# A change to a kernel

A Trainium2 kernel in raw Bass. Each change is traced through the code before it is run; then its result is given, and at the end why.

## The inputs

From the reference program:

~~~python
kernel_name = 'mk_decoder_postln_d1_seqx_r4_b80d73'
~~~

The reference program's inputs, by name, type and shape:

~~~text
x: float32 [2, 1024, 256]
ctx_1024: float32 [2, 64, 256]
mask_BxS2_ik0: int32 [2, 64]
L0_attn_qkv_w: float32 [768, 256]
L0_attn_qkv_b: float32 [768]
L0_attn_out_w: float32 [256, 256]
L0_attn_out_b: float32 [256]
L0_xattn_Wq: float32 [256, 256]
L0_xattn_Wk: float32 [256, 256]
L0_xattn_Wv: float32 [256, 256]
L0_xattn_Wo: float32 [256, 256]
L0_ffn_router_w: float32 [256, 16]
L0_ffn_router_b: float32 [16]
L0_ffn_w1: float32 [16, 256, 512]
L0_ffn_b1: float32 [16, 512]
L0_ffn_w2: float32 [16, 512, 256]
L0_ffn_b2: float32 [16, 256]
~~~

## The kernel

This version passes the check below. Parts that the changes do not touch are left out, as marked.

~~~python
from contextlib import ExitStack
import concourse.bass as bass
from concourse import mybir
from concourse.alu_op_type import AluOpType as ALU
F32 = mybir.dt.float32
F32R = mybir.dt.float32r
I32 = mybir.dt.int32
U32 = mybir.dt.uint32
ACT = mybir.ActivationFunctionType
AX = mybir.AxisListType
ds = bass.ds
P = 128
B, S, D = 2, 1024, 256
KD = D // P
NT = B * S // P
# ... lines 16 to 23 left out
E, K, I = 16, 4, 512
KI = I // P
CAP = B * S
SLOT = 256
RW = D + 2 * E
YW = D + E
YP = P + E
HOME = D + E
TOKENS = B * S
LEAST = (TOKENS * K) // SLOT
PAIRS_LEAST = LEAST // 2
PAIRS_MOST = (LEAST + E) // 2
NSTEP = 2 * PAIRS_MOST
EPS = 1e-5
NEG = -10000.0
HIDDEN = NEG * 4.0
POOL_SETUP = 30
TABLE_STEPS = 36
LOWEST, TAKEN = -3.0e38, -2.0e38
PAD = 8 - K
KEEP_OK, BV_OK, AL_OK, WVO_OK, VO_OK, TURNED_OK, KT_OK, SETUP_DVE = 2, 4, 5, 6, 8, 15, 17, 20
RAMP = 4
UNROLLED = 8
BIAS = 2
# ... lines 48 to 54 stand in the diff
    return 1 - k if isinstance(k, int) and k < 2 else k
def is_causal(t):
    return isinstance(t, int) and B <= t < 2 * B
def freed(t):
    return t + 1
def upto(t, ahead):
    return min(t + ahead, NT - 1) if isinstance(t, int) else t + ahead
def query_bank(t):
    return 6 if isinstance(t, int) and t < 2 else 4
def score_bank(t, p):
    return 4 if isinstance(t, int) and t == 0 else 2 * p
def at(fn, t, *more):
    return fn(t, t % 2, t // 2, *more)
def pipeline(eng, n, stages, ramp=None, ramp_steps=0, ending=None, unrolled=0, written=0, drain=True):
    depth = max(skew for skew, _ in stages)
    first = max(depth + depth % 2 + 2, unrolled)
    pairs = (n - first - written) // 2
    def static(t):
        for skew, fn in ramp if t < ramp_steps else ending if ending and t > n else stages:
            if 0 <= t - skew < n:
                fn(t - skew, (t - skew) % 2, (t - skew) // 2)
    for t in range(first):
        static(t)
    if pairs > 0:
        with eng.Fori(first // 2, first // 2 + pairs) as i:
            for q in range(2):
                for skew, fn in stages:
                    par = (q - skew) % 2
                    half = (q - skew - par) // 2
                    fn(i * 2 + (q - skew), par, i + half)
    for t in range(first + 2 * max(pairs, 0), n + depth if drain else n + 1):
        static(t)
def pipeline_upto(eng, more, stages, closing={}, begin=EARLY_STEPS):
    depth = max(skew for skew, _ in stages)
    first = EARLY_STEPS + depth + depth % 2 + 2
    for t in range(first):
        for skew, fn in stages:
            if t - skew >= begin:
                fn(t - skew, (t - skew) % 2, (t - skew) // 2)
    with eng.Fori(first // 2, PAIRS_MOST) as i:
        with eng.If(i < more + PAIRS_LEAST):
            for q in range(2):
                for skew, fn in stages:
                    par = (q - skew) % 2
                    fn(i * 2 + (q - skew), par, i + (q - skew - par) // 2)
    for q in range(depth):
        for skew, fn in stages:
            if q < skew:
                par = (q - skew) % 2
                closing.get((fn, skew - q), fn)(more * 2 + (2 * PAIRS_LEAST + q - skew), par, more + (PAIRS_LEAST + (q - skew - par) // 2))
def decoder_layer(nc, x, ctx, mask, qkv_w, qkv_b, out_w, out_b, wq, wk, wv, wo,
# ... lines 106 to 112 left out
    with ExitStack() as stack:
# ... lines 114 to 122 left out
        ps = stack.enter_context(nc.psum_tensor("ps", [P, 8, 512], F32))
# ... lines 124 to 150 left out
        column = sb("column", [P, P])
# ... lines 152 to 155 left out
        early = ExitStack()
        def sbe(name, shape, dt=F32):
            return sb(name, shape, dt, early)
# ... lines 159 to 227 left out
        early.close()
# ... lines 229 to 253 left out
        home_on = sbl("home_on", [P, 2, 2, E + 1])
        home_row = sbl("home_row", [P, 2, 2], U32)
# ... lines 256 to 269 left out
        chosen = sbl("chosen", [P, 2, NT, P], F32R)
        away = sbl("away", [P, 2, NT])
# ... lines 272 to 288 left out
        passed = sem("passed")
# ... lines 290 to 296 left out
        t1 = count("t1"); x1c = count("x1c")
# ... lines 298 to 308 left out
        tb = sem("tb"); tb_ps = sem("tb_ps"); tb_dve = sem("tb_dve"); b1_ok = sem("b1_ok")
# ... lines 310 to 313 left out
        hh = count("hh"); hl = count("hl"); yps = count("yps"); yok = count("yok")
        st_y = [[sem(f"st_y{p}{c}") for c in range(2)] for p in range(2)]
        hh_part = sem("hh_part"); hl_part = sem("hl_part"); yok_part = sem("yok_part")
        hm = count("hm"); hmon = count("hmon"); hmrow = count("hmrow")
        yhh = sem("yhh"); yll = sem("yll"); odd_ok = sem("odd_ok"); sh_in = sem("sh_in"); sh_pe = sem("sh_pe"); sh_act = sem("sh_act"); ld_sum = sem("ld_sum")
        pair_in = [sem(f"pair_in{m}") for m in range(NT // 2)]
        odd_in = [sem(f"odd_in{m}") for m in range(NT // 4)]
        pe_sum = sem("pe_sum"); ebns = sem("ebns"); ebna = sem("ebna"); evar = sem("evar"); erst = sem("erst"); shift_ok = sem("shift_ok"); eb = sem("eb"); eo = sem("eo")
# ... lines 322 to 332 left out
        def store_tiles(q, half, src, a, size):
            q.dma_start(half[a * P:(a + size) * P, :].rearrange("(a p) d -> p a d", p=P), src[:, a:a + size, 0:D]).then_inc(ld_sum, 16)
# ... lines 335 to 337 left out
        def _(sp):
# ... lines 339 to 349 left out
            sp.dma_start(rb[:], router_b.rearrange("(o e) -> o e", o=1).broadcast_to([P, E])).then_inc(ld_r, 16)
            for kc in range(KD):
                sp.dma_start(rw[:, kc], router_w[kc * P:(kc + 1) * P, :]).then_inc(ld_r, 16)
            for s in names:
                sp.sem_inc(s, BIAS)
            for s in (w1h, w1l, w2h, w2l, gtl, hh, hl, hmon):
                sp.sem_inc(s, EARLY_STEPS)
# ... lines 357 to 359 left out
            with sp.Fori(0, E * CAP // (4 * SLOT)) as i:
                sp.dma_start(xg_dram[ds(i * (4 * SLOT), 4 * SLOT), :].rearrange("(g p c) d -> p g c d", g=4, p=P),
                             zeros[:].unsqueeze(1).broadcast_to([P, 4, SLOT // P, RW])).then_inc(ld_zero, 16)
# ... lines 363 to 428 left out
            more = sp.value_load(more_pairs[0:1, 0:1], min_val=0, max_val=PAIRS_MOST - PAIRS_LEAST)
            pipeline_upto(sp, more, [(0, load_step), (1, load_down_step)])
            def load_even(m):
                sp.dma_start(total[:, 2 * m:2 * m + 2], sums[0][m * 2 * P:(m + 1) * 2 * P, :].rearrange("(a p) d -> p a d", p=P)).then_inc(pair_in[m], 16)
            for c in range(2):
                sp.wait_ge(st_y[1][c], more * 16 + 16 * (PAIRS_LEAST - 1))
            for m in range(NT // 4):
                sp.dma_start(total2[:, 4 * m:4 * m + 4], sums[1][m * 4 * P:(m + 1) * 4 * P, :].rearrange("(a p) d -> p a d", p=P)).then_inc(odd_in[m], 16)
            for c in range(2):
                sp.wait_ge(st_y[0][c], more * 16 + 16 * PAIRS_LEAST)
# ... lines 439 to 445 left out
        def _(pool):
# ... lines 447 to 477 left out
            pool.tensor_copy(column[:], column_i[:]).then_inc(c_pool, 1)
# ... lines 479 to 495 left out
            for b in range(B):
                pool.tensor_copy(hide_r[:, b], hide[:, b].unsqueeze(1).broadcast_to([P, KD * HPT, SK])).then_inc(mask_ok, 1)
            pool.wait_ge(c_dve, VO_OK)
            for t in range(NT // 2):
                pool.wait_ge(xT_ps, t + 1)
                pool.tensor_tensor(x_all[:, 2 * t:2 * t + 2, 0:D], x_all[:, 2 * t:2 * t + 2, 0:D], vo[:].unsqueeze(1).broadcast_to([P, 2, D]), ALU.add).then_inc(xres, 1)
# ... lines 502 to 507 left out
            for b in range(B):
                for hc in range(KD):
                    for r in range(2):
                        rows = slice(r * HALF, (r + 1) * HALF)
                        for kb, part in ((kb_h, kt_h), (kb_l, kt_l)):
                            kv = kv_step(pool.tensor_tensor(kb[rows, b * KD + hc], f(part[rows, hc, b * SK:(b + 1) * SK]).unsqueeze(1).broadcast_to([HALF, HPT, SK]),
                                                            blk[rows, r * HPT:(r + 1) * HPT].unsqueeze(2).broadcast_to([HALF, HPT, SK]), ALU.mult), kv)
                for a in range(2):
                    rows = slice(a * SK, (a + 1) * SK)
# ... lines 517 to 519 left out
            def root(t, p, k):
                pool.wait_ge(bna, done(t))
                pool.sem_inc(passed, 1)
# ... lines 523 to 525 left out
            pipeline(pool, NT, [(0, root)])
# ... lines 527 to 540 left out
            def ready(t):
# ... lines 542 to 544 left out
                pool.sem_inc(passed, 1)
            def dispatch(t, p, k):
                ready(t)
                for r in range(K):
                    send(t, p, k, r)
            def dispatch_half(t, p, k):
                ready(t)
                for r in range(K // 2):
                    send(t, p, k, r)
            def dispatch_other(t, p, k):
                for r in range(K // 2, K):
                    send(t, p, k, r)
            def dispatch_first(t, p, k):
                ready(t)
                send(t, p, k, 0)
            def dispatch_rest(t, p, k):
                for r in range(1, K):
                    send(t, p, k, r)
            steady = [(1, causal), (3, root2), (4, dispatch)]
            ending = [(4, dispatch_half), (3, root2), (4, dispatch_other)]
            closing = [(4, dispatch_first), (3, root2), (4, dispatch_rest)]
            pool.wait_ge(ld_zero, 16 * (E * CAP // (4 * SLOT) + 2))
            for t in range(NT + 4):
# ... lines 568 to 583 stand in the diff
                        in_=yb1[:, t, c] if early else yb[:, p, c], in_offset=None, compute_op=ALU.add).then_inc(st_y[p][c], 16)
# ... lines 585 to 593 stand in the diff
                    else:
                        pool.wait_ge(yok, done(t))
                    pool.sem_inc(passed, 1)
                    pool.indirect_dma_start(
                        out=sums[p], out_offset=bass.IndirectOffsetOnAxis(ap=home_row[:, p, c:c + 1], axis=0),
                        in_=yb[:, p, c], in_offset=None, compute_op=ALU.add).then_inc(st_y[p][c], 16)
            pool.wait_ge(tb, 1)
            more = pool.value_load(more_pairs[0:1, 0:1], min_val=0, max_val=PAIRS_MOST - PAIRS_LEAST)
            pipeline_upto(pool, more, [(3, results)], closing={(results, 2): results_halved, (results, 1): no_results}, begin=0)
            for m in range(NT // 2):
                pool.wait_ge(evar, m + 1)
                if m >= 2:
                    pool.wait_ge(eo, 2 * m - 2)
                pool.tensor_tensor(trstd[:, m % 2], tve[:, m % 2], mhalf[:].broadcast_to([P, 2]), ALU.pow).then_inc(erst, 1)
        @block.tensor
        def _(pe):
            def turn(bank, w):
                for kc in range(KD):
                    for ko in range(KD):
                        mm = pe.transpose(ps[:, bank, kc * D + ko * P:kc * D + (ko + 1) * P],
# ... lines 614 to 623 left out
            def values(t):
# ... lines 625 to 628 left out
                for a in range(2):
                    rows = slice((2 * t + a) * P, (2 * t + a + 1) * P)
# ... lines 631 to 745 left out
                    mm = pe.transpose(ps[:, 4 + kt // 4, (kt % 4) * P:(kt % 4 + 1) * P],
                                      prob[:, p, kt * P:(kt + 1) * P], ident[:])
                mm.then_inc(tp, 1)
            def attend(t, p, k):
                pe.wait_ge(ptl, done(t))
                pe.wait_ge(pth, done(t))
                pe.wait_ge(x1c, freed(t))
                b = t // TPB
                for kt in range(TPB):
                    mm = mm3(pe, ps[:, 7, 0:D], pT_h[:, kt], pT_l[:, kt],
                             v_h[:, ds(b * TPB + kt, 1), :].rearrange("p a d -> p (a d)"),
                             v_l[:, ds(b * TPB + kt, 1), :].rearrange("p a d -> p (a d)"), kt == 0, kt == TPB - 1)
                mm.then_inc(o_ps, 1)
            def turn_x1(t, p, k):
                pe.wait_ge(x1, done(t))
                pe.wait_ge(res, done(upto(t, 1)))
                for kc in range(KD):
                    mm = pe.transpose(ps[:, 7, D + kc * P:D + (kc + 1) * P], xs[:, p, kc * P:(kc + 1) * P], ident[:])
                mm.then_inc(t1, 1)
            def cquery(t, p, k):
                if not (isinstance(t, int) and t < 2):
                    cquery_of(t, p, k)
                if isinstance(t, int) and t == 2:
                    turn_x1(NT - 1, (NT - 1) % 2, (NT - 1) // 2)
            def cquery_of(t, p, k):
                pe.wait_ge(cql, freed(t) + 1)
                bank = query_bank(t)
                for oc in range(KD):
                    for ic in range(KD):
                        mm = pe.matmul(ps[:, bank, oc * P:(oc + 1) * P], wqT[:, ic, oc * P:(oc + 1) * P],
                                       x1T[:, ic, ds(p * S + tile_of(k) * P, P)], start=ic == 0, stop=ic == KD - 1)
                mm.then_inc(cq_ps, 1)
            def cscores(t, p, k):
                if not (isinstance(t, int) and t < 2):
                    cscores_of(t, p, k)
            def cscores_of(t, p, k):
                if isinstance(t, int) and is_causal(t - 1):
                    pe.wait_ge(first_ok, t - B)
                else:
                    pe.wait_ge(csub, freed(t) + 1)
                for r in range(2):
                    rows = slice(r * HALF, (r + 1) * HALF)
                    pe.matmul(ps[:, r], ones_r[rows], hide_r[rows, p].rearrange("p h k -> p (h k)"), start=True, stop=False)
                pe.wait_ge(cqc, done(t))
                pe.wait_ge(cql, done(t))
                for hc in range(KD):
                    for q, kb in ((cq_h, kb_h), (cq_h, kb_l), (cq_l, kb_h)):
                        for r in range(2):
                            rows = slice(r * HALF, (r + 1) * HALF)
# ... lines 795 to 797 left out
            def cturn_p(t, p, k):
# ... lines 799 to 809 left out
            def cattend_first(t, p, k):
# ... lines 811 to 814 left out
            def cattend_rest(t, p, k):
# ... lines 816 to 819 left out
            def turn_o(t, p, k):
# ... lines 821 to 826 left out
            def turn_shares(half):
                pe.wait_ge(sh_in, half + 1)
                for a in range(2):
                    mm = pe.transpose(ps[:, 0, (half * 2 + a) * P:(half * 2 + a + 1) * P], shares[:, half, a], ident[:])
                mm.then_inc(sh_pe, 1)
            def bias_sums(half):
                pe.wait_ge(sh_act, 2)
                for a in range(2):
                    for i in range(4):
                        rows = slice(2 * E * i, 2 * E * (i + 1))
                        m = i // 2 * (NT // 4) + half * 2 + i % 2
                        mm = pe.matmul(ps[:, m, a * D:(a + 1) * D], shT[rows, half * 2 + a], b2s[rows], start=a == 0, stop=False, skip_group_check=True)
                mm.then_inc(eb, 1)
            def project(t, p, k):
                pe.wait_ge(coca, done(t))
                if isinstance(t, int) and t == 0:
                    pe.wait_ge(x1c, done(NT - 1))
# ... lines 844 to 852 left out
            def positions(t, p, k):
                pe.wait_ge(lmk, done(t))
                pe.wait_ge(lcar, freed(t) + 1)
                pe.wait_ge(coc, done(upto(t, 1)))
                pe.matmul(ps[:, 6, D:D + E], tri_r[:], mk[:, p], start=True, stop=True)
                pe.matmul(ps[:, 6, D + E:D + 2 * E], ones_r[:], mk[:, p], start=True, stop=True).then_inc(pos_ps, 1)
            def last_scores(t, p, k):
                scores(t, p, k)
                if isinstance(t, int) and t == NT - 1:
                    pe.wait_ge(kv_ok, B * (4 * KD + 4))
                    pe.wait_ge(mask_ok, 4 + B)
                    cquery_of(0, 0, 0)
            def last_turn_x1(t, p, k):
                if isinstance(t, int) and t == NT - 2:
                    cscores_of(1, 1, 0)
                if not (isinstance(t, int) and t == NT - 1):
                    turn_x1(t, p, k)
                if isinstance(t, int) and t == NT - 3:
                    cquery_of(1, 1, 0)
                    cscores_of(0, 0, 0)
# ... lines 873 to 880 stand in the diff
                    pe.wait_ge(b1_gel, 1)
                else:
                    pe.wait_ge(gth, done(t - 1))
                for c in range(2):
                    for kc in range(KD):
                        mm = pe.transpose(ps[:, 4, kc * SLOT + c * P:kc * SLOT + (c + 1) * P],
                                          xg[:, p, c, kc * P:(kc + 1) * P], ident[:])
                mm.then_inc(gt, 1)
            def up_early(t, p, k, half):
                if half == 0:
                    pe.wait_ge(gth, done(t))
                    pe.wait_ge(f_w1[p], 16 * k + 16)
                    if t == 0:
                        pe.wait_ge(csub, done(NT - 1))
                    elif t == 1:
                        pe.wait_ge(cpc, done(NT - 1))
                    else:
                        pe.wait_ge(gel, done(t - 2))
                for j in range(half * KI // 2, (half + 1) * KI // 2):
                    for kc in range(KD):
                        mm = pe.matmul(ps[:, 2 * p + half, (j % 2) * SLOT:(j % 2 + 1) * SLOT], w1f[:, p, kc, j * P:(j + 1) * P], gT1[:, p, kc],
                                       start=kc == 0, stop=kc == KD - 1)
                if half == 1:
                    mm.then_inc(hps, 1)
            def down_early(t, p, k, c):
                if c == 0:
# ... lines 907 to 910 left out
                    else:
                        pe.wait_ge(yok, done(t - 1))
# ... lines 913 to 922 left out
            def turn_table():
                pe.wait_ge(tb_dve, TABLE_STEPS)
# ... lines 925 to 935 left out
            at(cturn_p, NT - 1)
            at(turn_early, 0)
            at(turn_o, NT - 2)
            at(up_early, 0, 0)
            at(positions, NT - 3)
            at(project, NT - 2)
            at(cattend_first, NT - 1)
            at(turn_early, 1)
            at(cattend_rest, NT - 1)
            at(up_early, 0, 1)
            at(turn_o, NT - 1)
            at(up_early, 1, 0)
            at(positions, NT - 2)
            at(project, NT - 1)
# ... lines 950 to 952 left out
            at(positions, NT - 1)
# ... lines 954 to 980 left out
            def up(t, p, k):
# ... lines 982 to 987 left out
                if isinstance(t, int) and t == EARLY_STEPS + 1:
                    pe.wait_ge(gth, done(EARLY_STEPS - 1))
                    pe.wait_ge(yok, done(EARLY_STEPS - 1))
# ... lines 991 to 996 left out
            def down(t, p, k):
                pe.wait_ge(hl, done(t))
                pe.wait_ge(hh, done(t))
                pe.wait_ge(w2l, done(t))
                pe.wait_ge(yok, freed(t))
                for c in range(2):
                    for j in range(KI):
                        mm = mm3(pe, ps[:, 6 + p, c * D:(c + 1) * D], h_h[:, p, j, c * P:(c + 1) * P],
                                 h_l[:, p, j, c * P:(c + 1) * P], w2_h[:, p, j], w2_l[:, p, j], j == 0, j == KI - 1)
                mm.then_inc(yps, 1)
            def down_halved(t, p, k):
                for half in range(2):
                    turn_shares(half)
                pe.wait_ge(w2l, done(t))
                pe.wait_ge(yok, freed(t))
                for c in range(2):
                    for j in range(KI):
                        pe.wait_ge(hl_part, 1 + j // (KI // 2))
                        mm = mm3(pe, ps[:, 6 + p, c * D:(c + 1) * D], h_h[:, p, j, c * P:(c + 1) * P],
                                 h_l[:, p, j, c * P:(c + 1) * P], w2_h[:, p, j], w2_l[:, p, j], j == 0, j == KI - 1)
                mm.then_inc(yps, 1)
# ... lines 1018 to 1042 stand in the diff
                for dst, base in ((bq, 0), (bv, 2 * D)):
                    act.dma_start(dst[:, kc:kc + 1], qkv_b[base + kc * P:base + (kc + 1) * P].rearrange("(p o) -> p o", o=1)).then_inc(ld_c, 16)
            act.dma_start(bo[:], out_b.rearrange("(o d) -> o d", o=1).broadcast_to([P, D])).then_inc(ld_c, 16)
            act.dma_start(mask_i[:].rearrange("p b k -> p (b k)"),
                          mask.rearrange("b k -> (b k)").rearrange("(o n) -> o n", o=1).broadcast_to([P, B * SK])).then_inc(ld_c, 16)
            def x_high(t):
                act.wait_ge(xT_ps, t + 1)
                act.activation(xT_h[:, :, t * 2 * P:(t + 1) * 2 * P], ps[:, t % 2].rearrange("p (k c) -> p k c", k=KD), ACT.Copy).then_inc(xTh, 1)
            def v_high(t):
                act.wait_ge(v_ps, t + 1)
                act.activation(v_h[:, 2 * t:2 * t + 2].rearrange("p a d -> p (a d)"), ps[:, 2 + t % 2], ACT.Copy).then_inc(vh, 1)
            x_high(0)
            act.wait_ge(c_mm, 1)
            act.activation(a_h[:].rearrange("p k c -> p (k c)"), ps[:, 6], ACT.Copy).then_inc(c_act, 1)
            x_high(1)
            act.wait_ge(c_mm, 2)
            act.activation(wvo_h[:].rearrange("p k c -> p (k c)"), ps[:, 7], ACT.Copy).then_inc(c_act, 1)
            def q_high(t, p, k):
                if not p and not (isinstance(t, int) and t == 0):
                    q_high_of(t, p, k)
            def q_high_of(t, p, k):
# ... lines 1064 to 1094 left out
            def x1_turned(t, p, k):
                act.wait_ge(t1, done(t))
                act.activation(x1T[:, :, ds(t * P, P)], ps[:, 7, D:2 * D].rearrange("p (k c) -> p k c", c=P),
                               ACT.Copy).then_inc(x1c, 1)
            def q_out(t, p, k):
# ... lines 1100 to 1107 left out
            def p_out(t, p, k):
# ... lines 1109 to 1113 left out
            def o_out(t, p, k):
# ... lines 1115 to 1118 left out
            def cexps(t, p, k):
# ... lines 1120 to 1124 left out
            def x1_again(t, p, k):
                act.wait_ge(x1u, freed(t))
                act.activation(x1q[:, p], x1T[:, :, ds(p * S + tile_of(k) * P, P)], ACT.Copy).then_inc(x1a, 1)
            def neg_max(t, p, k):
                act.wait_ge(l8, done(t))
                act.activation(lmax[:, p:p + 1], mx8[:, p, PAD:PAD + 1], ACT.Copy, scale=-1.0).then_inc(lmx, 1)
            def pack_shares(half):
                act.wait_ge(lsh, done(half * (NT // 2) + NT // 2 - 1))
                for a in range(2):
                    ins = act.activation(shares[:, half, a].rearrange("p (b j e) -> p b j e", b=B, e=2 * E),
                                         x_all[:].rearrange("p (b h j a) c -> p b h j a c", b=B, h=2, a=2)[:, :, half, :, a, D:RW], ACT.Copy)
                ins.then_inc(sh_in, 1)
            def turned_shares():
                act.wait_ge(sh_pe, 2)
                act.activation(shT[:].rearrange("e g c -> e (g c)"), ps[:, 0], ACT.Copy).then_inc(sh_act, 2)
            def rexps(t, p, k):
                act.wait_ge(lmx, done(t))
                act.wait_ge(lsh, freed(t))
                act.activation(lexp[:, p], lg[:, p, 0:E], ACT.Exp, bias=lmax[:, p:p + 1]).then_inc(lex, 1)
            def top_sum(t, p, k):
                act.wait_ge(lwi, freed(t))
                act.activation(top[:, p], mx8[:, p, PAD:PAD + K], ACT.Exp, bias=lmax[:, p:p + 1], accum_out=wsum[:, p:p + 1]).then_inc(lws, 1)
            def last_exps(t, p, k):
                exps(t, p, k)
                if isinstance(t, int) and t == NT - 1:
                    q_copy(0, 0, 0)
            def last_x1_turned(t, p, k):
                if isinstance(t, int) and t == NT - 2:
                    cexps_of(0, 0, 0)
                if not (isinstance(t, int) and t == NT - 1):
                    x1_turned(t, p, k)
# ... lines 1156 to 1162 stand in the diff
                act.wait_ge(gt, done(t))
                act.wait_ge(hps, freed(t))
                act.activation(gT1[:, p].rearrange("p k c -> p (k c)"), ps[:, 4], ACT.Copy).then_inc(gth, 1)
            def gelus_early(t, p, k):
                act.wait_ge(hps, done(t))
                act.wait_ge(yps, freed(t))
                for j in range(KI):
                    ins = act.activation(hf[:, p, j], ps[:, 2 * p + j // 2, (j % 2) * SLOT:(j % 2 + 1) * SLOT],
                                         ACT.Gelu, bias=b1s1[:, j, t:t + 1])
                ins.then_inc(gel, 1)
            def y_early(t, p, k):
                expert = act.value_load(tab1[0:1, EARLY_STEPS + t:EARLY_STEPS + t + 1], min_val=0, max_val=E - 1)
                act.wait_ge(yps, done(t))
                act.wait_ge(hm, done(t))
                for c in range(2):
                    ins = act.activation(yb1[:, t, c], ps[:, 5, c * D:(c + 1) * D], ACT.Copy, scale=home1[:, t, c, ds(expert, 1)])
                ins.then_inc(yok, 1)
            act.wait_ge(tb1, 1)
            act.dma_start(b1r[:], b1).then_inc(ld_c, 16)
            act.wait_ge(b1t, 1)
            act.activation(b1s1[:].rearrange("p j t -> p (j t)"), ps[:, 4, 0:KI * EARLY_STEPS], ACT.Copy).then_inc(b1_gel, 1)
            act.wait_ge(b1_gel, 1)
            at(p_out, NT - 1)
            at(copy_early, 0)
            at(neg_max, NT - 3)
            at(rexps, NT - 3)
            at(top_sum, NT - 3)
            at(o_out, NT - 2)
            at(x1_again, NT - 1)
            at(copy_early, 1)
            at(o_out, NT - 1)
            at(neg_max, NT - 2)
            at(rexps, NT - 2)
            at(top_sum, NT - 2)
# ... lines 1197 to 1199 left out
            at(neg_max, NT - 1)
            at(rexps, NT - 1)
            at(top_sum, NT - 1)
# ... lines 1203 to 1209 left out
            for half in range(2):
                pack_shares(half)
            at(y_early, 2)
            def y_out(t, p, k):
                expert = act.value_load(tab[1:2, ds(t, 1)], min_val=0, max_val=E - 1)
                act.wait_ge(yps, done(t))
                act.wait_ge(hmon, done(t))
                if not (isinstance(t, int) and t < EARLY_STEPS + 2):
                    for c in range(2):
                        act.wait_ge(st_y[p][c], 16 * k)
                act.sem_inc(passed, 1)
                for c in range(2):
                    ins = act.activation(yb[:, p, c], ps[:, 6 + p, c * D:(c + 1) * D], ACT.Copy, scale=home_on[:, p, c, ds(expert, 1)])
                ins.then_inc(yok, 1)
            def y_out_halved(t, p, k):
                expert = act.value_load(tab[1:2, ds(t, 1)], min_val=0, max_val=E - 1)
                act.wait_ge(yps, done(t))
                act.wait_ge(hmon, done(t))
                for c in range(2):
                    act.wait_ge(st_y[p][c], 16 * k)
                act.sem_inc(passed, 1)
# ... lines 1231 to 1236 stand in the diff
                act.activation(gT_h[:, p].rearrange("p k c -> p (k c)"), ps[:, p], ACT.Copy).then_inc(gth, 1)
                if isinstance(t, int) and t == EARLY_STEPS:
                    at(y_early, EARLY_STEPS - 1)
            def w2_high(t, p, k):
                act.wait_ge(f_w2[p], 16 * k + 16)
                act.wait_ge(yps, freed(t))
                act.activation(w2_h[:, p], w2f[:, p], ACT.Copy).then_inc(w2h, 1)
            def gelus(t, p, k):
                act.wait_ge(hps, done(t))
                act.wait_ge(hl, freed(t))
                act.wait_ge(hh, freed(t))
                if isinstance(t, int) and t < EARLY_STEPS + 2:
                    act.wait_ge(yps, freed(t))
                for j in range(KI):
                    ins = act.activation(hf[:, p, j], ps[:, 2 + 2 * p + j // 2, (j % 2) * SLOT:(j % 2 + 1) * SLOT],
                                         ACT.Gelu, bias=b1s[:, j, ds(t, 1)])
                ins.then_inc(gel, 1)
            def h_high(t, p, k):
                act.wait_ge(gel, done(t))
                act.wait_ge(yps, freed(t))
                act.activation(h_h[:, p], hf[:, p], ACT.Copy).then_inc(hh, 1)
            def gelus_halved(t, p, k):
                act.wait_ge(hps, done(t))
                act.wait_ge(hl, freed(t))
                act.wait_ge(hh, freed(t))
                act.wait_ge(yps, freed(t))
                for half in range(2):
                    js = slice(half * KI // 2, (half + 1) * KI // 2)
                    for j in range(js.start, js.stop):
                        ins = act.activation(hf[:, p, j], ps[:, 2 + 2 * p + j // 2, (j % 2) * SLOT:(j % 2 + 1) * SLOT],
                                             ACT.Gelu, bias=b1s[:, j, ds(t, 1)])
                    ins.then_inc(b1_gel, 1)
# ... lines 1269 to 1275 stand in the diff
                act.wait_ge(hmon, done(t))
                for c in range(2):
                    act.activation(y_h[:, c], ps[:, 6 + p, c * D:(c + 1) * D], ACT.Copy, scale=home_on[:, p, c, ds(expert, 1)]).then_inc(yhh, 1)
            act.wait_ge(b1_ok, 1)
            act.wait_ge(tb, 1)
            more = act.value_load(more_pairs[0:1, 0:1], min_val=0, max_val=PAIRS_MOST - PAIRS_LEAST)
            pipeline_upto(act, more, [(3, y_out), (0, g_high), (1, w2_high), (1, gelus), (1, h_high)],
                          closing={(y_out, 2): y_out_halved, (y_out, 1): y_split, (gelus, 1): gelus_halved, (h_high, 1): no_high})
            for m in range(NT // 2):
                act.wait_ge(shift_ok, m + 1)
                for a in range(2):
                    act.activation(ot[:, 2 * m + a], ps[:, m, a * D:(a + 1) * D], ACT.Identity,
                                   bias=shift[:, m % 2, a:a + 1], scale=trstd[:, m % 2, a:a + 1]).then_inc(eo, 1)
        @block.vector
        def _(dve):
            n = [0]
            def step(ins):
                n[0] += 1
                ins.then_inc(c_dve, 1)
            def low(o, src, hi):
# ... lines 1296 to 1310 left out
            for kc in range(KD):
                step(dve.tensor_copy(bvr[:, kc], bv[:, kc:kc + 1].broadcast_to([P, P])))
# ... lines 1313 to 1344 left out
            for t in range(NT // 2):
# ... lines 1346 to 1363 left out
                if t == 4:
                    dve.wait_ge(c_mm, 4)
                    step(dve.tensor_tensor(kt[:].rearrange("p k (b s) -> p k b s", s=SK), ps[:, 5, 0:D].rearrange("p (k b s) -> p k b s", b=B, s=SK),
                                           keep[:].unsqueeze(1).broadcast_to([P, KD, B, SK]), ALU.mult))
# ... lines 1368 to 1384 left out
            def finish(t, p, k):
# ... lines 1386 to 1394 left out
                dve.sem_inc(passed, 1)
# ... lines 1396 to 1424 left out
            def sub_max_of(t, p, k):
                dve.wait_ge(cmx, done(t))
                dve.wait_ge(ctp, freed(t))
                dve.tensor_tensor(prob[:, p].rearrange(heads, k=SK), scored(t, p),
                                  hmax[:, p].unsqueeze(2).broadcast_to([P, HEADS, SK]), ALU.subtract).then_inc(csub, 1)
# ... lines 1430 to 1449 left out
            pipeline(dve, NT, [(3, last_finish), (2, p_low), (3, early_norm1), (1, last_max), (0, q_low)])
            pv = ps[:, 5, 0:PAIRS * 2 * VW].rearrange("p (h c) -> p h c", c=VW)
            def head_inv(t, p, k):
                dve.wait_ge(co_ps, done(t))
                dve.reciprocal(hinv[:, p].unsqueeze(2), pv[:, :, DK:VW]).then_inc(cinv, 1)
            def head_norm(t, p, k):
                dve.wait_ge(cinv, done(t))
                dve.wait_ge(cot, freed(t))
                dve.tensor_tensor(octx[:, p].rearrange("p (h d) -> p h d", d=DK), pv[:, :, 0:DK],
                                  hinv[:, p].unsqueeze(2).broadcast_to([P, HEADS, DK]), ALU.mult).then_inc(co, 1)
# ... lines 1460 to 1462 left out
            def aggr2(t, p, k):
                dve.wait_ge(cbns, done(t))
                dve.sem_inc(passed, 1)
# ... lines 1466 to 1474 left out
            def largest(t, p, k):
                dve.wait_ge(lgb, done(t))
                dve.wait_ge(lws, freed(t))
                dve.sem_inc(passed, 1)
                dve.max(mx8[:, p, PAD:PAD + 8], lg[:, p, 0:E]).then_inc(l8, 1)
            def without_top(t, p, k):
                dve.wait_ge(l8, done(t))
                dve.sem_inc(passed, 1)
# ... lines 1483 to 1495 left out
            def rows_of(t, p, k):
                dve.wait_ge(pos_ps, done(t))
                dve.wait_ge(lcar, freed(t) + 1)
                dve.tensor_tensor(taken[:, p], ps[:, 6, D:D + 2 * E].rearrange("p (a e) -> p a e", e=E),
                                  taken[:, 1 - p, 1].unsqueeze(1).broadcast_to([P, 2, E]), ALU.add).then_inc(lcar, 1)
# ... lines 1501 to 1503 left out
            def slots(t, p, k):
                dve.wait_ge(lpm, done(t))
                dve.sem_inc(passed, 1)
# ... lines 1507 to 1520 left out
            def tstep(ins):
                m[0] += 1
                ins.then_inc(tb_dve, 1)
                dve.wait_ge(tb_dve, m[0])
            def table_early(t, p, k):
                if isinstance(t, int) and t == EARLY_TILES - 1:
                    tstep(dve.scalar_tensor_tensor(cnt[:], iota16[:], -float(CAP), taken[:, p, 1], ALU.mult, ALU.add))
                    tstep(dve.scalar_tensor_tensor(cmp8[:], cnt[:].unsqueeze(2).broadcast_to([P, E, NB]), -float(SLOT - 1),
                                                   thr[:].unsqueeze(1).broadcast_to([P, E, NB]), ALU.add, ALU.is_gt))
                    tstep(dve.tensor_reduce(full[:], cmp8[:], AX.X, ALU.add))
                    tstep(dve.tensor_tensor(cmpe[:], trie[:], full[:].unsqueeze(1).broadcast_to([P, E, E]), ALU.mult))
                    tstep(dve.tensor_reduce(ends1[:], cmpe[:], AX.X, ALU.add))
                if isinstance(t, int) and t == EARLY_TILES:
                    tstep(dve.tensor_tensor(past1[:], ends1[0:1].unsqueeze(1).broadcast_to([1, EARLY_STEPS, E]),
                                            sid1[:].unsqueeze(2).broadcast_to([1, EARLY_STEPS, E]), ALU.is_le))
                    tstep(dve.tensor_reduce(es1[:], past1[:], AX.X, ALU.add))
                    tstep(dve.tensor_tensor(past1[:], past1[:], full[0:1].unsqueeze(1).broadcast_to([1, EARLY_STEPS, E]), ALU.mult))
# ... lines 1538 to 1546 left out
            def early_home(t, p, k):
                dve.wait_ge(f_x[p], 16 * k + 16)
                dve.tensor_copy(home_row1[:, t], xg[:, p, :, HOME]).then_inc(hmrow, 1)
# ... lines 1550 to 1557 left out
            pipeline(dve, NT, order + [(4, table_early)], ramp=ramp, ramp_steps=2 * B + 1, ending=ending, unrolled=UNROLLED, written=ROUNDED_OUT)
            dve.wait_ge(lcar, done(NT - 1))
            tstep(dve.scalar_tensor_tensor(cnt[:], iota16[:], -float(CAP), taken[:, (NT - 1) % 2, 1], ALU.mult, ALU.add))
            tstep(dve.tensor_tensor(cmp8[:], cnt[:].unsqueeze(2).broadcast_to([P, E, NB]),
                                    thr[:].unsqueeze(1).broadcast_to([P, E, NB]), ALU.is_gt))
            tstep(dve.tensor_reduce(ntile[:], cmp8[:], AX.X, ALU.add))
            tstep(dve.tensor_tensor(ntile[:], ntile[:], kept[:], ALU.subtract))
            tstep(dve.tensor_tensor(cmpe[:], trie[:], ntile[:].unsqueeze(1).broadcast_to([P, E, E]), ALU.mult))
# ... lines 1566 to 1570 left out
            tstep(dve.tensor_scalar(stepe[:], iota16[0:NSTEP], es[:], None, ALU.is_equal))
# ... lines 1572 to 1581 left out
            assert m[0] == TABLE_STEPS, m[0]
# ... lines 1583 to 1587 left out
            def split_w1(t, p, k):
# ... lines 1589 to 1596 left out
            def w2_low(t, p, k):
# ... lines 1598 to 1600 left out
            def home_in(t, p, k):
                dve.wait_ge(f_x[p], 16 * k + 16)
                dve.wait_ge(hmon, freed(t))
                dve.tensor_copy(home[:, p], xg[:, p, :, D:HOME + 1]).then_inc(hm, 1)
            def home_further(t, p, k):
                dve.wait_ge(hm, done(t))
                dve.wait_ge(hmrow, freed(t))
                dve.wait_ge(yok, freed(t))
                dve.tensor_copy(home_on[:, p], home[:, p]).then_inc(hmon, 1)
            def g_low(t, p, k):
                dve.wait_ge(gth, done(t))
                dve.wait_ge(hps, freed(t))
                dve.tensor_tensor(gT_l[:, p].rearrange(flat), ps[:, p], f(gT_h[:, p].rearrange(flat)), ALU.subtract).then_inc(gtl, 1)
            def h_low(t, p, k):
                dve.wait_ge(hh, done(t))
                dve.wait_ge(yps, freed(t))
                dve.tensor_tensor(h_l[:, p], hf[:, p], f(h_h[:, p]), ALU.subtract).then_inc(hl, 1)
            def h_low_halved(t, p, k):
                dve.wait_ge(yps, freed(t))
                for half in range(2):
# ... lines 1621 to 1656 stand in the diff
                dve.wait_ge(pe_sum, m + 1)
                for a in range(2):
                    dve.bn_stats(tbn[:, m % 2, a], ps[:, m, a * D:(a + 1) * D]).then_inc(ebns, 1)
                dve.wait_ge(ebns, 2 * m + 2)
                if m >= 2:
                    dve.wait_ge(shift_ok, m - 1)
                for a in range(2):
                    dve.bn_aggr(tmv[:, m % 2, a], tbn[:, m % 2, a]).then_inc(ebna, 1)
                if m >= 1:
                    shifts(m - 1)
                dve.wait_ge(ebna, 2 * m + 2)
                if m >= 2:
                    dve.wait_ge(erst, m - 1)
                dve.tensor_scalar(tve[:, m % 2], tmv[:, m % 2, :, 1], EPS, None, ALU.add).then_inc(evar, 1)
            shifts(NT // 2 - 1)
_INS = ['x', 'ctx_1024', 'mask_BxS2_ik0', 'L0_attn_qkv_w', 'L0_attn_qkv_b', 'L0_attn_out_w', 'L0_attn_out_b',
        'L0_xattn_Wq', 'L0_xattn_Wk', 'L0_xattn_Wv', 'L0_xattn_Wo', 'L0_ffn_router_w', 'L0_ffn_router_b',
        'L0_ffn_w1', 'L0_ffn_b1', 'L0_ffn_w2', 'L0_ffn_b2']
def kernel(**inputs):
    import numpy as np
# ... lines 1677 to 1688 left out
~~~

## The check

Each version is built for the chip and then run in the instruction-level simulator with its race detector on. The run must end, and the outputs must be finite and agree with the reference within bounds. A version can fail by a data race, a semaphore race, a deadlock, NaN or inf, wrong values, a read of memory that it has not written, or a refusal by the build. The simulator fills memory that was never written with NaN and refuses most reads of bytes that still belong to an earlier tile.

## Change 1, to the kernel above

~~~diff
--- before.py
+++ after.py
@@ -48,7 +48,6 @@
 EARLY_STEPS = 4
 EARLY_TILES = 10
 ROUNDED_OUT = 4
-AHEAD = 5
 def done(t):
     return t + 1 + BIAS
 def tile_of(k):
@@ -568,16 +567,22 @@
                 for skew, fn in steady if t <= NT else ending if t == NT + 1 else closing:
                     if 0 <= t - skew < NT:
                         fn(t - skew, (t - skew) % 2, (t - skew) // 2)
+            def home_rows(t, p, k):
+                pool.wait_ge(hmon, done(t))
+                pool.sem_inc(passed, 1)
+                pool.tensor_copy(home_row[:, p], home_on[:, p, :, E]).then_inc(hmrow, 1)
             def results(t, p, k):
-                pool.wait_ge(yok, done(t))
-                pool.wait_ge(hmrow, done(t))
+                early = isinstance(t, int) and t < EARLY_STEPS
                 if isinstance(t, int) and t == 0:
                     pool.wait_ge(ld_sum, 16 * (TPB + TOKENS // SLOT + 1))
                 elif not (isinstance(t, int) and t < 2):
                     for c in range(2):
                         pool.wait_ge(st_y[p][c], 16 * k)
+                if not early:
+                    home_rows(t, p, k)
+                pool.wait_ge(hmrow, done(t))
+                pool.wait_ge(yok, done(t))
                 pool.sem_inc(passed, 1)
-                early = isinstance(t, int) and t < EARLY_STEPS
                 for c in range(2):
                     pool.indirect_dma_start(
                         out=sums[p], out_offset=bass.IndirectOffsetOnAxis(ap=home_row1[:, t, c:c + 1] if early else home_row[:, p, c:c + 1], axis=0),
@@ -585,9 +590,10 @@
             def no_results(t, p, k):
                 pass
             def results_halved(t, p, k):
-                pool.wait_ge(hmrow, done(t))
                 for c in range(2):
                     pool.wait_ge(st_y[p][c], 16 * k)
+                home_rows(t, p, k)
+                pool.wait_ge(hmrow, done(t))
                 for c in range(2):
                     if c == 0:
                         pool.wait_ge(yok_part, 1)
@@ -873,8 +879,8 @@
             pipeline(pe, NT, [(2, turn_p), (4, last_turn_x1), (1, last_scores), (0, query), (2, attend)],
                      ramp=[(1, scores), (2, turn_p), (4, last_turn_x1), (0, query), (2, attend)], ramp_steps=3)
             pe.wait_ge(ld_b2, 16 * 4)
-            pipeline(pe, NT, [(1, cscores), (3, turn_o), (2, cturn_p), (4, positions), (3, project), (2, cattend_first),
-                              (0, cquery), (2, cattend_rest)], unrolled=UNROLLED, drain=False)
+            pipeline(pe, NT, [(1, cscores), (3, turn_o), (2, cturn_p), (4, positions), (3, project), (0, cquery),
+                              (2, cattend_first), (2, cattend_rest)], unrolled=UNROLLED, drain=False)
             def turn_early(t, p, k):
                 pe.wait_ge(f_x[p], 16 * k + 16)
                 if t == 0:
@@ -1018,25 +1024,24 @@
             more = pe.value_load(more_pairs[0:1, 0:1], min_val=0, max_val=PAIRS_MOST - PAIRS_LEAST)
             pipeline_upto(pe, more, [(0, turn_g), (1, up), (2, down)], closing={(down, 1): down_halved})
             def add_chosen(m):
-                pe.wait_ge(odd_ok, m + 1)
+                pe.wait_ge(tb_dve, TABLE_STEPS + 4 + m // (NT // 4) * 2)
                 for a in range(2):
                     for c in range(2):
                         for y in (y_h, y_l):
-                            pe.matmul(ps[:, m, a * D:(a + 1) * D], chosen[:, c, 2 * m + a], y[:, c], start=False, stop=False, skip_group_check=True)
+                            mm = pe.matmul(ps[:, m, a * D:(a + 1) * D], chosen[:, c, 2 * m + a], y[:, c], start=False, stop=False, skip_group_check=True)
+                mm.then_inc(eb, 1)
             def add_even(m):
+                pe.wait_ge(odd_ok, m + 1)
                 pe.wait_ge(pair_in[m], 32)
                 pe.matmul(ps[:, m], ident[:], total[:, 2 * m:2 * m + 2].rearrange("p a d -> p (a d)"), start=False, stop=True, skip_group_check=True).then_inc(pe_sum, 1)
             bias_sums(0)
             pe.wait_ge(yok, more * 2 + (2 * PAIRS_LEAST - 1 + BIAS))
             pe.wait_ge(yll, 2)
             bias_sums(1)
-            pe.wait_ge(tb_dve, TABLE_STEPS + 4)
-            for m in range(AHEAD):
+            for m in range(NT // 2):
                 add_chosen(m)
             for m in range(NT // 2):
                 add_even(m)
-                if m % 2 == 1 and AHEAD + m // 2 < NT // 2:
-                    add_chosen(AHEAD + m // 2)
         @block.scalar
         def _(act):
             for kc in range(KD):
@@ -1156,7 +1161,7 @@
                 if isinstance(t, int) and t == NT - 3:
                     q_copy(1, 1, 0)
             pipeline(act, NT, [(2, p_high), (4, last_x1_turned), (0, q_high), (1, last_exps)])
-            pipeline(act, NT, [(4, neg_max), (4, rexps), (4, top_sum), (3, o_out), (2, p_out), (1, cexps), (2, x1_again), (0, q_out)],
+            pipeline(act, NT, [(4, neg_max), (4, rexps), (4, top_sum), (3, o_out), (2, p_out), (0, q_out), (1, cexps), (2, x1_again)],
                      ramp=[(4, neg_max), (4, rexps), (4, top_sum), (3, o_out), (2, p_out), (0, q_out), (1, cexps), (2, x1_again)], ramp_steps=RAMP,
                      unrolled=UNROLLED, drain=False)
             def copy_early(t, p, k):
@@ -1231,6 +1236,7 @@
                 for c in range(2):
                     act.activation(yb[:, p, c], ps[:, 6 + p, c * D:(c + 1) * D], ACT.Copy,
                                    scale=home_on[:, p, c, ds(expert, 1)]).then_inc(yok_part if c == 0 else yok, 1)
+                turned_shares()
             def g_high(t, p, k):
                 act.wait_ge(gt, done(t))
                 act.wait_ge(hps, freed(t))
@@ -1269,7 +1275,7 @@
                     act.wait_ge(b1_gel, half + 2)
                     act.activation(h_h[:, p, js], hf[:, p, js], ACT.Copy).then_inc(hh_part, 1)
             def no_high(t, p, k):
-                turned_shares()
+                pass
             def y_split(t, p, k):
                 expert = act.value_load(tab[1:2, ds(t, 1)], min_val=0, max_val=E - 1)
                 act.wait_ge(yps, done(t))
@@ -1621,36 +1627,36 @@
                     js = slice(half * KI // 2, (half + 1) * KI // 2)
                     dve.wait_ge(hh_part, half + 1)
                     dve.tensor_tensor(h_l[:, p, js], hf[:, p, js], f(h_h[:, p, js]), ALU.subtract).then_inc(hl_part, 1)
-            def home_rows(t, p, k):
-                dve.wait_ge(hmon, done(t))
-                if not (isinstance(t, int) and t < EARLY_STEPS + 2):
-                    for c in range(2):
-                        dve.wait_ge(st_y[p][c], 16 * k)
-                dve.tensor_copy(home_row[:, p], home_on[:, p, :, E]).then_inc(hmrow, 1)
+            def no_choice(t, p, k):
+                pass
             def choose(t, p, k):
                 dve.wait_ge(hmon, done(t))
                 for c in range(2):
                     dve.tensor_scalar(away[:, c], tile0[:], -1.0, home_on[:, p, c, E:E + 1], ALU.mult, ALU.add).then_inc(tb_dve, 1)
                 dve.wait_ge(tb_dve, TABLE_STEPS + 2)
-                for c in range(2):
-                    dve.tensor_tensor(chosen[:, c], column[:].unsqueeze(1).broadcast_to([P, NT, P]),
-                                      away[:, c].unsqueeze(2).broadcast_to([P, NT, P]), ALU.is_equal).then_inc(tb_dve, 1)
+                choose_half(0)
                 expert = dve.value_load(tab[1:2, ds(t, 1)], min_val=0, max_val=E - 1)
                 dve.wait_ge(yhh, 2)
                 for c in range(2):
                     dve.scalar_tensor_tensor(y_l[:, c], ps[:, 6 + p, c * D:(c + 1) * D], home_on[:, p, c, ds(expert, 1)], f(y_h[:, c]),
                                              ALU.mult, ALU.subtract).then_inc(yll, 1)
+                choose_half(1)
+            def choose_half(half):
+                tiles = slice(half * NT // 2, (half + 1) * NT // 2)
+                for c in range(2):
+                    dve.tensor_tensor(chosen[:, c, tiles], column[:].unsqueeze(1).broadcast_to([P, NT // 2, P]),
+                                      away[:, c, tiles].unsqueeze(2).broadcast_to([P, NT // 2, P]), ALU.is_equal).then_inc(tb_dve, 1)
             dve.wait_ge(tb, 1)
             at(split_up, EARLY_STEPS)
             more = dve.value_load(more_pairs[0:1, 0:1], min_val=0, max_val=PAIRS_MOST - PAIRS_LEAST)
-            pipeline_upto(dve, more, [(0, split_w1), (3, home_rows), (2, home_further), (0, home_in), (0, g_low), (1, w2_low), (1, h_low)], closing={(h_low, 1): h_low_halved, (home_rows, 1): choose})
+            pipeline_upto(dve, more, [(0, split_w1), (3, no_choice), (2, home_further), (0, home_in), (0, g_low), (1, w2_low), (1, h_low)], closing={(h_low, 1): h_low_halved, (no_choice, 1): choose})
             def shifts(m):
                 dve.wait_ge(erst, m + 1)
                 if m >= 2:
                     dve.wait_ge(eo, 2 * m - 2)
                 dve.scalar_tensor_tensor(shift[:, m % 2], tmv[:, m % 2, :, 0], -1.0, trstd[:, m % 2], ALU.mult, ALU.mult).then_inc(shift_ok, 1)
             for m in range(NT // 2):
-                dve.wait_ge(eb, 1 + m // 2 % 2)
+                dve.wait_ge(eb, 3 + m)
                 dve.wait_ge(odd_in[m // 2], 16)
                 dve.tensor_tensor(ps[:, m], ps[:, m], total2[:, 2 * m:2 * m + 2].rearrange("p a d -> p (a d)"), ALU.add).then_inc(odd_ok, 1)
             for m in range(NT // 2):
~~~

### Trace

1. Hunks in order.
- `AHEAD` goes.
- `home_rows` moves from the vector queue to the Pool queue inside `results`; it touches `home_on`, `home_row`, `hmon`, `hmrow`, `st_y`.
- `results_halved` gets the same call.
- Tensor pipeline: `(0, cquery)` moves ahead of `(2, cattend_first)`.
- `add_chosen` waits on `tb_dve` and increments `eb`; `add_even` takes the `odd_ok` wait; the closing loops split.
- Scalar pipeline: `(0, q_out)` moves ahead of `(1, cexps)`.
- `turned_shares` moves from `no_high` to the end of `y_out_halved` (bank 0, `sh_pe`, `sh_act`).
- Vector: `choose` is split into `choose_half`; the sum loop waits `eb` at `3 + m`.

2. `AHEAD`: the two printed uses are removed with it. Any use in the omitted lines cannot be seen.

3. `home_row` as written by Pool. `results(4)`: p=0, k=2. It waits `st_y[0][c]` >= 32, met by the stores of steps 0 and 2. `home_rows(4)` waits `hmon` >= 7, the vector engine's `home_further(4)` (BIAS 2, EARLY_STEPS 4 preset, one increment). The copy raises `hmrow`: early_home gave 2+4=6, so it becomes 7, and `pool.wait_ge(hmrow, done(t))` asks 7 before the indirect DMA reads the offsets. The Trainium skill's GPSIMD page says consecutive Pool instructions do not order the Q7 cores; this completion wait supplies the order. For t=6, k=3: `st_y` >= 48 on both halves means the DMA of step 4 that read `home_row[:, 0]` has landed before the overwrite. That is the line that closes WAR.

4. Is the copy legal? Both operands are in SBUF, shape [P, 2], fp32 to U32 conversion. Pool already converts in `pool.tensor_copy(column[:], column_i[:])`. No PSUM is touched.

5. Could `hmrow`, now incremented from Pool as well, be a semaphore race? The vector engine makes four early increments; Pool's first comes after `results(3)` waited for 6, which needs all four. So Pool's increments are strictly later, and value 7 has only one meaning. The vector's `home_further(6)` waits `freed(6)` = 7: exactly Pool's read of `home_on[:, 0]` for step 4. Overwriting `home_on` is thus still guarded.

6. Does that tie a cycle? `home_further(6)` needs Pool `home_rows(4)`, which needs `results(3)` issued, so `yok` for step 3, plus `hmon` for step 4. `home_further(6)` already needs `yok` 7, step 4's output. `y_out(4)` needs `yps` and `hmon` of step 4, both from earlier trips. For a middle t: Pool `home_rows(t-2)` needs `yok(t-3)`, whose `h_low(t-3)` ran on the vector queue at trip t-2, while the wait is at trip t+2. No cycle. In `results` the copy precedes the `yok` wait, so it is not late.

7. `home_row` is allocated after `early.close()`, possibly over earlier bytes. Pool's first write follows `hmon` of step 4, an increment of the same vector queue that used to write it, so every order that queue had at that increment holds here too.

8. The last steps. N = 2*more + 2*PAIRS_LEAST. Pool closing: q=0 `results(N-3)`, q=1 `results_halved(N-2)`, q=2 nothing. `results_halved` waits both `st_y[0][c]`, copies, waits `hmrow` and then `yok_part` or `yok`. Vector: `no_choice` with skew 3 keeps the depth, and key `(no_choice, 1)` at q=2 gives `choose(N-1)`, as before. Step N-1 is never scattered, so it needs no `home_row`.

9. Tensor queue: `cquery(T)` now runs before `cattend_first(T-2)`. It waits `cql` >= T+2 = done(T-1), already required by `cscores(T-1)` at the head of the trip, so it cannot block newly. Bank 4 of the previous query has been read, since `cqc` and `cql` for T-1 were awaited there. At T=2 the bank 4 content is from the first pipeline's `turn_p`, whose readers `attend` awaited through `ptl` and `pth`. `turn_x1(15)` also moves earlier; it needs `x1` and `res` of tile 15, products of the first pipeline, not of `cattend_first(0)`.

10. Scalar queue: `q_out(T)` before `cexps(T-1)`. It needs `cquery(T)`, behind `cscores(T-1)`, `turn_o(T-3)`, `cturn_p(T-2)`, `positions(T-4)`, `project(T-3)`. `project` needs `coca` of T-3, from `o_out(T-3)` earlier in the same scalar trip; `cturn_p(T-2)` concerns exponentials of an earlier trip; `positions(T-4)` needs the routing chain, whose scalar parts `neg_max`, `rexps`, `top_sum` come first. Nothing printed there needs `cexps(T-1)` or `x1_again(T-2)`. The ramp already used this order. The vector `order` list and the body of `cturn_p` are left out, so this closes on the printed lines only.

11. `turned_shares` after `y_out_halved`. The tensor queue transposes shares at the start of `down_halved` (q=1), needing `sh_in` only; `y_out_halved(N-2)` needs `yps` of `down(N-2)`, issued at q=0. Then `sh_pe` reaches 2, the copy runs and `sh_act` becomes 2. `down_halved` does not wait `sh_act`; `bias_sums` after it does. `y_split` follows on the scalar queue and needs `yps` of N-1, from `down_halved`. No cycle. Bank 0 is next written by `bias_sums(0)`, after `sh_act`.

12. `bias_sums`: half 0 gives m = 0, 1, 4, 5; half 1 gives 2, 3, 6, 7. Banks 4 and 5 were read by the last gelus, finished before `hl_part`. Bank 7 is read by `y_split` and `choose`; `pe.wait_ge(yll, 2)` precedes half 1. Bank 6's reader is covered by the `yok` wait.

13. `choose`: `tb_dve` is 36; two `away` increments make 38; `choose_half(0)` 40 for tiles 0..7; `choose_half(1)` 42 for tiles 8..15. `add_chosen(3)` reads tiles 6, 7 with a wait of 40; `add_chosen(4)` reads 8, 9 with 42. Shapes [P, 8, P] agree. `choose_half(1)` waits on nothing from the tensor queue; the `yhh` wait before it is met by `y_split`.

14. `eb`: two from the bias sums, one per `add_chosen`. The vector's wait for m is 3+m, so m=0 asks 3, m=7 asks 10, and 10 is the final total. All increments are on the in-order tensor queue, so bias and chosen writes to bank m are complete. The vector then rewrites bank m while the tensor engine is at a later bank; `add_even(m)` comes after `odd_ok` >= m+1. No bank meeting.

15. Does accumulation survive the vector write? The PSUM page says vector writes leave the `has_written` bits alone. `bias_sums` set them on both column halves, so `add_even` with `start=False` adds onto the vector's sum. Every term enters once: bias, chosen, odd, even. `pe_sum` still gates `bn_stats`.

16. Weighing: no fault found. The riskiest new access is Pool's rewrite of `home_row`, closed by `pool.wait_ge(st_y[p][c], 16 * k)` and `pool.wait_ge(hmrow, done(t))`. The remaining doubt is the pipeline reorder against the unseen vector order. The forecast is a pass.

Verdict before the run: it passes the check (chance of passing: 85 in 100).

### Result

The version failed with a data race.

~~~text
PsumBankConflict: PSUM bank conflict (core 0): PE WRITE(ps) and the earlier Activation READ(ps) both use PSUM bank 7, partitions 0-31, and nothing orders them: the earlier instruction is Activation instruction #93 and engine PE is only synchronized with Activation instructions through #92.
Prior Instruction I-4024 : ACT Activation wait:S[t1]>=17 out=[dt.float32@x1T_set+1792:[[4096, 128], [2048, 2], [1, 128]]] in=[dt.float32@ps_set+3840:[[4096, 128], [1, 256]], 0, 1, 0] func=ActivationFunctionType.Copy  update:S[x1c]++1
Current Instruction I-2552 :  PE Matmult wait:S[res]>=18 out=[dt.float32@ps_set+3840:[[4096, 128], [1, 128]]] in=[dt.float32@ident_set:[[128, 128], [1, 128]], dt.float32@xs_set+256:[[512, 128], [1, 128]]] start_tensor_calc=True stop_tensor_calc=True is_transpose=True tile_size=(128, 128) tile_position=(0, 0) 
~~~

## Trying a fix

The PE write lands at `ps_set+3840`, bank 7 from column 256, reads `xs_set+256` (p=1), and waits `res>=18`: it is `turn_x1(15)`, called in `cquery(2)`. The earlier Activation read waits `t1>=17` and writes `x1T_set+1792`: it is `x1_turned(14)`. Nothing printed in `turn_x1` awaits `x1c`; the last such wait, in `attend(15)`, asks 16, which covers `x1_turned(13)`. Before the change `cattend_first(0)` ran ahead of `cquery(2)` and likely awaited later Activation work (its body is left out). Moving `(0, cquery)` removed that order; step 9 checked only `x1` and `res`. The tensor queue must await `x1c` at `done(NT - 2)`, 17, before this transpose. At other tiles the preceding `attend` already asks the right count, so the wait belongs in `cquery`, and the new order stays.

~~~diff
--- before.py
+++ after.py
@@ -773,4 +773,5 @@
                     cquery_of(t, p, k)
                 if isinstance(t, int) and t == 2:
+                    pe.wait_ge(x1c, done(NT - 2))
                     turn_x1(NT - 1, (NT - 1) % 2, (NT - 1) // 2)
             def cquery_of(t, p, k):
~~~

A count of 17 on `x1c` means that `x1_turned(14)` has finished reading bank 7. Its `t1` increment comes from the first tensor pipeline, so the wait should not close a cycle, and the increment to 18 needs `turn_x1(15)` itself, which follows the wait. The remaining risk is a second fault in the reordered pipelines or the final sums, hidden by this early stop; a pass is more likely than not. Chance of passing: 80 in 100.

The patched version passed the check.

The run confirms that waiting for 17 on `x1c` closes the reported race and that the rest of change 1 then passes; the patched version was not run on a chip. The patch cures the fault and gives up no part of the change. A wait for `freed(t) + 1` on `x1c` inside `turn_x1` asks the same 17 at t=15, so it should mend it too (not run). What `cattend_first(0)` awaited remains a guess at left-out lines.

## Why change 1 failed

The PSUM page of the Trainium skill makes a TensorE write against a ScalarE read in one bank and quadrant a `PSUM_COLLISION`, which can return wrong data; here the write also replaces the columns being read. A chip run could be harmed if the two overlap (not run). Before the change, `cattend_first(0)` stood ahead of the write; its wait was likely on `p_out(0)`, behind the reader in the Activation queue.

The trace in hindsight. Step 9 went wrong. It said of `turn_x1(15)` that "it needs `x1` and `res` of tile 15, products of the first pipeline, not of `cattend_first(0)`". That names only the two semaphores that `turn_x1` awaits, and `x1` of tile 15 is raised by `norm1(NT - 1)` in the vector engine's second pipeline, not in the first. It assumed without checking that the output region in bank 7 was free. The wait `pe.wait_ge(x1c, done(NT - 1))` in `project` comes too late to free it.

Step 9 also said `cscores(T-1)` at the head of the trip already waits for `cql`. At T=2 `cscores(1)` is skipped; the wait for 4 was in `cscores_of(1)`, called from `last_turn_x1`, so that conclusion survives.

Step 14 said that the vector rewrites bank m "while the tensor engine is at a later bank". At m=7 no later bank is left: the tensor queue is then in `add_even`, where `odd_ok` keeps the two apart, so its conclusion stands.

Step 16's "no fault found" fell with step 9. It placed doubt on the pipeline reorder but tied it to the vector order, not to bank 7. Step 2 miscounted: besides the definition, the diff removes three printed lines that use `AHEAD`, not two, which has no bearing on the race.

To carry over. When a stage is moved ahead of another in an engine's queue, list the last access by each other engine to every PSUM bank and quadrant that it touches, and the last conflicting accesses to its SBUF bytes. For each, find the wait, direct or through other engines, that by its count still orders the two. Include special calls issued only on one trip, such as `turn_x1` at `t == 2`.
